# A change to a kernel

A Trainium2 kernel in Tile. Each change is traced through the code before it is run; then its result is given, and at the end why.

## The inputs

From the reference program:

~~~python
kernel_name = 'mk_gnn_preln_d1_gnn_r8_07dfc9'
def setup_inputs(seed: int=0):
    np.random.seed(seed)
    _w = jnp.asarray
    def _rec_inputs():
        import jax
        import jax.numpy as jnp
        _gk = jax.random.key(seed)
        x = -8.776e-05 + 1 * jax.random.normal(jax.random.fold_in(_gk, 1), (2500, 256), jnp.float32)
        src = jax.random.randint(jax.random.fold_in(_gk, 2), (80000,), 0, 2500, jnp.int32)
        dst = jax.random.randint(jax.random.fold_in(_gk, 3), (80000,), 0, 2500, jnp.int32)
        _o = jnp.argsort(dst, stable=True)
        src = src[_o]
        dst = dst[_o]
        return (x, src, dst)
    x, src, dst = _rec_inputs()
    def _L0_gnn_setup():
        import jax, jax.numpy as jnp
        import numpy as np
        N = 2500
        E = 40000
        DIN = 256
        DOUT = 256
        L = 3
        def _edge_conv(x, src, dst, W, b):
            xi = x[dst]
            xj = x[src]
            m = jnp.concatenate([xi, xj - xi], axis=-1) @ W + b
            s = jax.ops.segment_sum(m, dst, num_segments=N)
            cnt = jax.ops.segment_sum(jnp.ones((dst.shape[0],), m.dtype), dst, num_segments=N)
            return s / jnp.maximum(cnt, 1.0)[:, None]
        key = jax.random.key(seed)
        ks = jax.random.split(key, 4 + 2 * L)
        x = jax.random.normal(ks[0], (N, DIN), dtype=jnp.float32)
        edge_index = jax.random.randint(ks[1], (2, E), 0, N, dtype=jnp.int64)
        scale = 0.05
        inp = {'x': x, 'edge_index': edge_index}
        din = DIN
        for l in range(L):
            inp[f'W{l}'] = jax.random.normal(ks[2 + l], (2 * din, DOUT), dtype=jnp.float32) * scale
            inp[f'b{l}'] = jnp.zeros((DOUT,), dtype=jnp.float32)
            din = DOUT
        cat_dim = DIN + L * DOUT
        inp['Wf'] = jax.random.normal(ks[2 + L], (cat_dim, DOUT), dtype=jnp.float32) * scale
        inp['bf'] = jnp.zeros((DOUT,), dtype=jnp.float32)
        return inp
    _L0_gnn_all = _L0_gnn_setup()
    _L0_gnn_in = {k: v for k, v in _L0_gnn_all.items() if k in ('W0', 'b0', 'W1', 'b1', 'W2', 'b2', 'Wf', 'bf')}
    del _L0_gnn_all
    return {'x': x, 'src': src, 'dst': dst, 'L0_gnn_W0': _L0_gnn_in['W0'], 'L0_gnn_b0': _L0_gnn_in['b0'], 'L0_gnn_W1': _L0_gnn_in['W1'], 'L0_gnn_b1': _L0_gnn_in['b1'], 'L0_gnn_W2': _L0_gnn_in['W2'], 'L0_gnn_b2': _L0_gnn_in['b2'], 'L0_gnn_Wf': _L0_gnn_in['Wf'], 'L0_gnn_bf': _L0_gnn_in['bf']}
~~~

## The kernel

This version passes the check below. Parts that the changes do not touch are left out, as marked.

~~~python
from contextlib import ExitStack
import concourse.bass as bass
import concourse.tile as tile
from concourse import mybir
from concourse.masks import make_identity
from concourse._compat import with_exitstack
F32 = mybir.dt.float32
I32 = mybir.dt.int32
AF = mybir.ActivationFunctionType
OP = mybir.AluOpType
PSUM = bass.MemoryType.PSUM
DRAM = bass.MemoryType.DRAM
@with_exitstack
def general(ctx: ExitStack, tc: tile.TileContext, x, src, dst, Ws, bs, Wf, bf, out):
    nc = tc.nc
    P = 128
    N, D = x.shape
    E = src.shape[0]
    NT = (N + P - 1) // P
    NP = NT * P
    LAST = N - (NT - 1) * P
    L = len(Ws)
    DC = D // P
    NCH = E // P
    J = 5
    NB = NCH // J
    EB = J * P
    G = 512
    NG = NP // G
    TG = G // P
    KL = 5
    CELLS = NP * NP
    BIG = 4096.0
    assert E == NCH * P and NCH == NB * J and NP % G == 0 and NT % KL == 0 and EB < BIG
    assert CELLS + EB < 2 ** 24
    const = ctx.enter_context(tc.tile_pool(name="const", bufs=1))
    dram = ctx.enter_context(tc.tile_pool(name="dram", bufs=1, space=DRAM))
    ps_big = ctx.enter_context(tc.tile_pool(name="ps_big", bufs=2, space=PSUM))
    ps_one = ctx.enter_context(tc.tile_pool(name="ps_one", bufs=1, space=PSUM))
    ps_mix = ctx.enter_context(tc.tile_pool(name="ps_mix", bufs=2, space=PSUM))
    work = ctx.enter_context(tc.tile_pool(name="work", bufs=2))
    at = dram.tile([CELLS + EB, 1], F32, name="at")
    build = ctx.enter_context(ExitStack())
    bpool = build.enter_context(tc.tile_pool(name="build", bufs=1))
    bwork = build.enter_context(tc.tile_pool(name="bwork", bufs=3))
    src_i = bpool.tile([P, NCH], I32, name="src_i")
    dst_i = bpool.tile([P, NCH], I32, name="dst_i")
    nc.sync.dma_start(src_i, src.rearrange("(p c) -> p c", p=P))
    nc.scalar.dma_start(dst_i, dst.rearrange("(p c) -> p c", p=P))
    ZW = 5120
    zeros = bpool.tile([P, ZW], F32, name="zeros")
# ... lines 52 to 56 left out
    ident = const.tile([P, P], F32, name="ident")
    make_identity(nc, ident)
    ones = const.tile([P, 1], F32, name="ones")
    nc.vector.memset(ones, 1.0)
    acc = const.tile([P, NT, D], F32, name="acc")
# ... lines 62 to 67 left out
    def row_of(v, name):
        t = const.tile([P, D], F32, name=name)
        nc.scalar.dma_start(t, bass.AP(tensor=v.tensor, offset=v.offset, ap=[[0, P], [1, D]]))
        return t
    wf_sb = const.tile([P, (L + 1) * DC, D], F32, name="wf_sb")
# ... lines 73 to 75 left out
    for l in range(L):
        w = const.tile([P, 2 * DC, D], F32, name=f"w{l}")
# ... lines 78 to 80 left out
    order = bpool.tile([P, EB], I32, name="order")
    nc.gpsimd.iota(order, pattern=[[1, EB]], base=0, channel_multiplier=-1)
    spare_i = bpool.tile([P, J], I32, name="spare_i")
    nc.gpsimd.iota(spare_i, pattern=[[P, J]], base=CELLS, channel_multiplier=1)
    spare = bpool.tile([P, J], F32, name="spare")
    nc.vector.tensor_copy(spare, spare_i)
    weight = bpool.tile([P, J, EB], F32, name="weight")
# ... lines 88 to 90 left out
    key = bpool.tile([P, NCH], F32, name="key")
    nc.vector.scalar_tensor_tensor(key, src_i, float(NP), dst_i, op0=OP.mult, op1=OP.add)
    past = bpool.tile([P, NB, J], F32, name="past")
# ... lines 94 to 97 left out
    def behind(d):
        for o in latest:
            tc.add_manual_dep(d.ins, o.ins.name,
                              mybir.DependencyInfo(mybir.DependencyClass.Sync, mybir.DependencyReason.DATA),
                              reason="the same cells")
    def count_block(b):
        row = ps_big.tile([P, 2, G], F32, name="big").rearrange("p a n -> p (a n)")
# ... lines 105 to 107 left out
        found = bwork.tile([P, J], F32, name="found")
        for j in range(J):
            c = b * J + j
            junk = bwork.tile([P, EB], F32, name="junk", bufs=1)
            nc.vector.scalar_tensor_tensor(junk, row[:, :EB], key[:, c:c + 1], weight[:, j, :],
                                           op0=OP.is_equal, op1=OP.mult, accum_out=found[:, j:j + 1])
        cell = bwork.tile([P, J], F32, name="cell")
        nc.vector.scalar_tensor_tensor(cell, found, BIG, past[:, b, :], op0=OP.is_lt, op1=OP.mult)
        cell_i = bwork.tile([P, J], I32, name="cell_i")
# ... lines 117 to 127 left out
    h = [const.tile([P, NT, D], F32, name=f"h{i}") for i in range(2)]
    hT = const.tile([P, DC, NP], F32, name="hT")
    def take(l, t):
        ht = h[l % 2][:, t, :]
        pt = ps_one.tile([P, DC, P], F32, name="pt")
# ... lines 133 to 135 left out
        pf = ps_one.tile([P, D], F32, name="pf")
# ... lines 137 to 143 left out
    def normalize(t):
        stats = work.tile([P, 6], F32, name="stats")
        nc.vector.bn_stats(stats, acc[:, t, :])
        mv = work.tile([P, 2], F32, name="mv")
        nc.vector.bn_aggr(mv, stats)
        rs = work.tile([P, 1], F32, name="rs")
        nc.vector.tensor_scalar(rs, mv[:, 1:2], 1e-5, None, op0=OP.add)
        nc.scalar.activation(rs, rs, AF.Sqrt)
        nc.vector.reciprocal(rs, rs)
        n = work.tile([P, D], F32, name="n")
        nc.vector.tensor_scalar(n, acc[:, t, :], mv[:, 0:1], rs, op0=OP.subtract, op1=OP.mult)
        nc.scalar.activation(h[0][:, t, :], n, AF.Relu)
        nc.vector.tensor_add(acc[:, t, :], acc[:, t, :], bf_sb)
    wd = [const.tile([P, DC, D], F32, name=f"wd{l}") for l in range(L)]
# ... lines 158 to 167 left out
    stream = ctx.enter_context(tc.tile_pool(name="stream", bufs=4))
    some = const.tile([P, NT], F32, name="some")
    share = const.tile([P, NT], F32, name="share")
    def group(l, g):
        hl, hn = h[l % 2], h[(l + 1) % 2]
        pa = ps_big.tile([P, 2, G], F32, name="big")
        if l == 0:
            total = work.tile([P, G], F32, name="total")
        for q in range(0, NT, KL):
            a = stream.tile([P, KL, G], F32, name="a")
# ... lines 178 to 187 left out
        agg = work.tile([P, DC, G], F32, name="agg")
        nc.vector.tensor_copy(agg[:, 0, :], pa[:, 0, :])
        nc.scalar.copy(agg[:, 1, :], pa[:, 1, :])
        if l == 0:
            pc = ps_one.tile([P, D], F32, name="pf")
# ... lines 193 to 198 left out
        for s in range(TG):
            t = g * TG + s
            pm = ps_mix.tile([P, 2, D], F32, name="pm")
# ... lines 202 to 207 left out
            m = work.tile([P, D], F32, name="m")
# ... lines 209 to 218 left out
    def __init__(self, tc, engine):
        self.tc, self.engine = tc, engine
    def __getattr__(self, name):
        call = getattr(self.engine, name)
        def ordered(*args, **kwargs):
            return self.tc.keep_in_program_order(call(*args, **kwargs))
        return ordered
DONE = object()
def run(it):
    for _ in it:
        pass
def weave(one, n_one, two, n_two):
    i = j = 0
    while one is not None or two is not None:
        if two is None or (one is not None and i * n_two <= j * n_one):
            if next(one, DONE) is DONE:
                one = None
            i += 1
        else:
            if next(two, DONE) is DONE:
                two = None
            j += 1
def chain(*its):
    for it in its:
        yield from it
@with_exitstack
def by_windows(ctx: ExitStack, tc: tile.TileContext, x, src, dst, Ws, bs, Wf, bf, out, missing):
    nc = tc.nc
    PE, DVE, ACT, POOL, SP = nc.tensor, nc.vector, nc.scalar, nc.gpsimd, nc.sync
    DVEo, POOLo, ACTo, SPo = (InOrder(tc, e) for e in (DVE, POOL, ACT, SP))
    P = 128
    N, D = x.shape
    E = src.shape[0]
    NT = (N + P - 1) // P
    NP = NT * P
    LAST = N - (NT - 1) * P
    L = len(Ws)
    DC = D // P
    R = E // P
    W = 6
    CH = 2
    S = 8
    CAP = CH * P
    NW = (N + W - 1) // W
    NV = NW * W
    WG = (NW + P - 1) // P
    NB = NT * W
    BW = 4
    GWS = []
    while sum(GWS) < NW:
        GWS.append(min(84, NW - sum(GWS)))
    G = max(GWS) * W
    NG = len(GWS)
    FAR = 1024.0
    PAD = 96
    assert NP * FAR < 2 ** 24 and W <= S and NT * S <= 256
    MORE = 4 - R % 4
    HR = (R + MORE) // 2
# ... lines 277 to 279 left out
    const = ctx.enter_context(tc.tile_pool(name="const", bufs=1))
    dram = ctx.enter_context(tc.tile_pool(name="wdram", bufs=1, space=DRAM))
    ps_agg = ctx.enter_context(tc.tile_pool(name="ps_agg", bufs=2, space=PSUM))
    ps = ctx.enter_context(tc.tile_pool(name="ps", bufs=4, space=PSUM))
    wpool = ctx.enter_context(tc.tile_pool(name="wpool", bufs=2))
    hot = ctx.enter_context(tc.tile_pool(name="hot", bufs=2))
    def bank():
        return ps.tile([P, 512], F32, name="bank")
    def two_banks():
        return ps_agg.tile([P, DC, 512], F32, name="pa")
    acc = const.tile([P, NT, D], F32, name="acc")
    hT = const.tile([P, DC, NP], F32, name="hT")
    zh = const.tile([P, NT, D], F32R, name="zh")
    zl = const.tile([P, NT, D], F32R, name="zl")
    key_m = const.tile([P, NW, CH, 4], BF16, name="key_m")
    key_n = const.tile([P, NW, CH, 4], BF16, name="key_n")
    away = const.tile([P, WG, CAP], BF16, name="away")
    cnt = const.tile([P, NP], BF16, name="cnt")
    share = const.tile([P, NT], F32, name="share")
    brow = const.tile([P, L, D], F32, name="brow")
    bf_sb = const.tile([P, D], F32, name="bf_sb")
    ident = const.tile([P, P], F32, name="ident")
    ones = const.tile([P, 1], F32, name="ones")
    ones_b = const.tile([1, 1], BF16, name="ones_b")
    ident_b = const.tile([P, P], BF16, name="ident_b")
    iota_m = const.tile([P, P], BF16, name="iota_m")
    iota_n = const.tile([P, NB], BF16, name="iota_n")
    deg = const.tile([P, WG, W], F32, name="deg")
    gsum = const.tile([P, WG, W + 2], F32, name="gsum")
    nc_ = const.tile([P, W + 2], F32, name="nc_")
    deg_b = const.tile([P, WG, W], BF16, name="deg_b")
    lim = const.tile([P, WG], F32, name="lim")
    a_dram = [dram.tile([P, NT, G], F32, name=f"a_dram{g}") for g in range(NG)]
    apools = [ctx.enter_context(tc.tile_pool(name="apool0", bufs=1))]
    pre = ctx.enter_context(ExitStack())
    pp = pre.enter_context(tc.tile_pool(name="pre", bufs=1))
    pw = pre.enter_context(tc.tile_pool(name="prework", bufs=2))
    dst_rows = dst.rearrange("(p c) -> p c", p=P)
    dst_i = pp.tile([P, R], I32, name="dst_i")
    SP.dma_start(dst_i, dst_rows)
    next_i = pp.tile([P, 1], I32, name="next_i")
# ... lines 321 to 323 left out
    def load_x(queue, a, b):
        queue.dma_start(acc[:, a:min(b, NT - 1), :], xr[:, a:min(b, NT - 1), :])
        if b == NT:
            queue.dma_start(acc[:LAST, NT - 1, :], x[(NT - 1) * P:N, :])
    batches = [(0, 2), (2, 6), (6, 8), (8, 14), (14, NT)]
    chunks = [(0, 2), (2, 6), (6, 12), (12, NT)]
    load_x(ACT, *chunks[0])
    load_x(SP, *chunks[1])
    load_x(ACT, *chunks[2])
    ws = [None] * L
    wfs = [None] * (L + 1)
    def load_wb(l, queue=SP):
        ws[l] = wpool.tile([P, DC, D], F32, name="wt"), wpool.tile([P, DC, D], F32, name="wb")
        queue.dma_start(ws[l][1], Ws[l][D:2 * D, :].rearrange("(c p) d -> p c d", p=P))
    def load_wt(l, queue=SP):
        queue.dma_start(ws[l][0], Ws[l][0:D, :].rearrange("(c p) d -> p c d", p=P))
    def load_wf(l, queue=SP):
        wfs[l] = wpool.tile([P, DC, D], F32, name="wf")
        queue.dma_start(wfs[l], Wf[l * D:(l + 1) * D, :].rearrange("(c p) d -> p c d", p=P))
    load_wb(0)
    load_x(SP, *chunks[3])
    lim_i = pp.tile([P, WG], I32, name="lim_i")
    POOLo.iota(lim_i, pattern=[[P * W, WG]], base=0, channel_multiplier=W)
    limr_i = pp.tile([P, WG * P], I32, name="limr_i")
    POOLo.iota(limr_i, pattern=[[W, WG * P]], base=0, channel_multiplier=0)
    row_i = pp.tile([P, MORE], I32, name="row_i")
    POOLo.iota(row_i, pattern=[[0, MORE]], base=-P, channel_multiplier=1)
    make_identity(nc, ident)
    im_i = pp.tile([P, NT * S], I32, name="im_i")
    POOL.iota(im_i, pattern=[[1, NT * S]], base=0, channel_multiplier=0)
    POOL.memset(brow, 0.0)
    nc_i = pp.tile([P, W + 2], I32, name="nc_i")
    POOL.iota(nc_i, pattern=[[-1, W + 2]], base=1, channel_multiplier=0)
    for l in range(L):
        SP.dma_start(brow[PAD:PAD + 1, l, :], bs[l].rearrange("(o d) -> o d", o=1))
    DVE.memset(ones, 1.0)
    DVE.memset(ones_b, 1.0)
    DVE.memset(cnt[:, NV:], 0.0)
    POOL.tensor_copy(ident_b, ident)
    warm = pp.tile([P, 1], F32, name="warm")
    ACT.activation(warm, ones, AF.Sqrt)
    limr = pp.tile([P, WG * P], F32, name="limr")
    first = pp.tile([P, 1], F32, name="first")
    after = pp.tile([P, 1], F32, name="after")
    behind = pp.tile([P, WG * P], F32, name="behind")
    pick = pp.tile([P, WG * P], F32R, name="pick")
    dst_r = pp.tile([P, R + MORE], F32R, name="dst_r")
    base = pp.tile([P, WG], F32, name="base")
    start_f = pp.tile([P, WG], F32, name="start_f")
    start_i = pp.tile([P, WG], I32, name="start_i")
# ... lines 374 to 376 left out
    def pick_rows():
        DVEo.tensor_copy(lim, lim_i)
        DVEo.tensor_copy(limr, limr_i)
        DVEo.memset(after, float(2 ** 20))
        DVEo.tensor_copy(dst_r[:, :MORE], row_i)
        ACTo.copy(dst_r[:, MORE:], dst_i)
        DVEo.tensor_copy(first, dst_i[:, 0:1])
        DVEo.memset(first[0:1], -1.0)
        DVEo.tensor_copy(after[:P - 1], next_i[:P - 1])
        DVEo.tensor_scalar(behind, limr, after, None, op0=OP.is_gt)
        DVEo.scalar_tensor_tensor(pick, limr, first, behind, op0=OP.is_gt, op1=OP.subtract)
    def search(i):
        pr = two_banks()
        for o in range(2):
            PE.matmul(pr[:, o, :HR], pick[:, i * P:(i + 1) * P], dst_r[:, o * HR:(o + 1) * HR], start=True, stop=True)
        junk = pp.tile([P, 2, HR], BF16, name="junk1")
        DVEo.tensor_scalar(junk, pr[:, :, :HR], lim[:, i:i + 1], None, op0=OP.is_lt, op1=OP.add,
                           accum_out=base[:, i:i + 1])
        DVEo.scalar_tensor_tensor(start_f[:, i:i + 1], pr[:, 0, 0:1], float(R), base[:, i:i + 1],
                                  op0=OP.mult, op1=OP.add)
        DVEo.tensor_scalar(start_f[:, i:i + 1], start_f[:, i:i + 1], float(P * R - MORE), 0.0, op0=OP.add, op1=OP.max)
        DVEo.tensor_scalar(start_i[:, i:i + 1], start_f[:, i:i + 1], float(E - CAP), None, op0=OP.min)
    def get_edges(i):
        es = pp.tile([P, CAP], I32, name=f"es{i}")
        ed = pp.tile([P, CAP], I32, name=f"ed{i}")
        for t, of in ((ed, dst_e), (es, src_e)):
            POOLo.indirect_dma_start(
                out=t, out_offset=None, in_=of,
                in_offset=bass.IndirectOffsetOnAxis(ap=start_i[:, i:i + 1], axis=0))
        edges[i] = es, ed
    def keys(i):
        n = min(P, NW - i * P)
        es, ed = edges[i]
        DVE.tensor_scalar(away[:, i, :], ed, lim[:, i:i + 1], None, op0=OP.subtract)
        lo_i = pw.tile([P, CAP], I32, name="lo_i")
        DVE.tensor_scalar(lo_i, es, P - 1, None, op0=OP.bitwise_and)
        km = pw.tile([P, CAP], F32, name="km")
        ACT.copy(km, lo_i)
        hi_i = pw.tile([P, CAP], I32, name="hi_i")
        DVE.tensor_scalar(hi_i, es, ~(P - 1), 4, op0=OP.bitwise_and, op1=OP.logical_shift_right)
        near = pw.tile([P, CAP], F32, name="near")
        DVE.tensor_scalar(near, away[:, i, :], 0.0, float(W - 1), op0=OP.max, op1=OP.min)
        kn = pw.tile([P, CAP], F32, name="kn")
        DVE.scalar_tensor_tensor(kn, near, FAR, hi_i, op0=OP.mult, op1=OP.add)
        DVE.scalar_tensor_tensor(kn, away[:, i, :], 1.0 - FAR, kn, op0=OP.mult, op1=OP.add)
        yield
        pt = bank()
        for q, k in enumerate((km, kn)):
            for j in range(CH):
                PE.transpose(pt[:, q * CAP + j * P:q * CAP + (j + 1) * P], k[:, j * P:(j + 1) * P], ident)
        for q, to in enumerate((key_m, key_n)):
            ACT.copy(to[:, i * P:i * P + n, :, :].rearrange("p n j r -> p j n r"),
                     pt[:, q * CAP:(q + 1) * CAP].rearrange("p (j n) -> p j n", j=CH)[:, :, :n]
                     .unsqueeze(3).to_broadcast([P, CH, n, 4]))
        yield
    def degrees(i):
        for q in range(W + 2):
            junk = hot.tile([P, CAP], BF16, name="junk2")
            ACT.activation(junk, away[:, i, :], AF.Relu, bias=nc_[:, q:q + 1], accum_out=gsum[:, i, q:q + 1])
            if q % 2:
                yield
        DVE.scalar_tensor_tensor(deg[:, i, :], gsum[:, i, 1:W + 1], -2.0, gsum[:, i, 0:W], op0=OP.mult, op1=OP.add)
        DVE.tensor_add(deg[:, i, :], deg[:, i, :], gsum[:, i, 2:W + 2])
        DVE.tensor_copy(deg_b[:, i, :], deg[:, i, :])
        for w0 in range(0, min(P, NW - i * P), P // 2):
            n = min(P // 2, NW - i * P - w0)
            pc = bank()
            for c in range(W):
                PE.matmul(pc[:, :n * W].rearrange("p (w c) -> p w c", c=W)[:, :, c],
                          deg_b[:, i, c:c + 1].to_broadcast([P, P]), ident_b[:, w0:w0 + n], start=True, stop=True)
            ACT.copy(cnt[:, (i * P + w0) * W:(i * P + w0 + n) * W], pc[:, :n * W])
            yield
    def shares():
        cnt_n = bank()
        for t in range(NT):
            PE.matmul(cnt_n[:, t:t + 1], cnt[0:1, t * P:(t + 1) * P], ones_b, start=True, stop=True)
        found = hot.tile([P, 1], F32, name="found")
        DVE.reduce_sum(found, deg.rearrange("p i c -> p (i c)"), axis=mybir.AxisListType.X)
        pf = bank()
        PE.matmul(pf[0:1, 0:1], found, ones, start=True, stop=True)
        DVE.tensor_scalar(missing, pf[0:1, 0:1], float(E), None, op0=OP.not_equal)
        yield
        some = hot.tile([P, NT], F32, name="some")
        DVE.tensor_scalar(share, cnt_n[:, :NT], 1.0, None, op0=OP.max)
        DVE.reciprocal(share, share)
        DVE.tensor_scalar(some, cnt_n[:, :NT], 1.0, None, op0=OP.min)
        DVE.tensor_mul(share, share, some)
        yield
    mv = pp.tile([P, NT, 2], F32, name="mv")
    rs = pp.tile([P, NT], F32, name="rs")
    off = pp.tile([P, NT], F32, name="off")
    def stats(b):
        t0, t1 = batches[b]
        sts = {}
        for t in range(t0, t1 + 1):
            if t < t1:
                sts[t] = pw.tile([P, 6], F32, name="st", bufs=3)
                DVEo.bn_stats(sts[t], acc[:, t, :])
            if t > t0:
                DVEo.bn_aggr(mv[:, t - 1, :], sts[t - 1])
        DVEo.tensor_scalar(rs[:, t0:t1], mv[:, t0:t1, 1], 1e-5, None, op0=OP.add)
        ACT.activation(rs[:, t0:t1], rs[:, t0:t1], AF.Sqrt)
    def scales(b):
        t0, t1 = batches[b]
        DVEo.reciprocal(rs[:, t0:t1], rs[:, t0:t1])
        DVEo.scalar_tensor_tensor(off[:, t0:t1], mv[:, t0:t1, 0], -1.0, rs[:, t0:t1], op0=OP.mult, op1=OP.mult)
    def turn(q):
        pt = two_banks()
        for i in range(2):
            t = 2 * q + i
            h0 = pw.tile([P, D], F32, name="h0")
            if i and q >= 2:
                POOLo.tensor_scalar(h0, acc[:, t, :], rs[:, t:t + 1], off[:, t:t + 1], op0=OP.mult, op1=OP.add)
            else:
                ACT.activation(h0, acc[:, t, :], AF.Identity, bias=off[:, t:t + 1], scale=rs[:, t:t + 1])
            for c in range(DC):
                PE.transpose(pt[:, i, c * P:(c + 1) * P], h0[:, c * P:(c + 1) * P], ident)
        ACT.activation(hT[:, :, 2 * q * P:(2 * q + 2) * P].rearrange("p c (i n) -> p i c n", i=2),
                       pt[:, :, :D].rearrange("p i (c n) -> p i c n", c=DC), AF.Relu)
    def nodes_split(l, t):
        pz = bank()
        for c in range(DC):
            PE.matmul(pz[:, :D], hT[:, c, t * P:(t + 1) * P], ws[l][1][:, c, :],
                      start=(c == 0), stop=(c == DC - 1))
        sc = share[:, t:t + 1]
        if t == NT - 1:
            zf = hot.tile([P, D], F32, name="zf")
            if l:
                DVE.scalar_tensor_tensor(zf, pz[:, :D], sc, brow[:, l, :], op0=OP.mult, op1=OP.add)
            else:
                DVE.tensor_add(zf, pz[:, :D], brow[:, l, :])
            ACT.copy(zh[:, t, :], zf)
            DVE.tensor_sub(zl[:, t, :], zf, zh[:, t, :].bitcast(F32))
        elif l:
            ACT.activation(zh[:, t, :], pz[:, :D], AF.Copy, scale=sc)
            DVE.scalar_tensor_tensor(zl[:, t, :], pz[:, :D], sc, zh[:, t, :].bitcast(F32),
                                     op0=OP.mult, op1=OP.subtract)
    def first_split(t, n):
        pz = bank()
        for i in range(n):
            for c in range(DC):
                PE.matmul(pz[:, i * D:(i + 1) * D], hT[:, c, (t + i) * P:(t + i + 1) * P], ws[0][1][:, c, :],
                          start=(c == 0), stop=(c == DC - 1))
        ACT.copy(zh[:, t:t + n, :], pz[:, :n * D].rearrange("p (i d) -> p i d", i=n))
        DVE.tensor_sub(zl[:, t:t + n, :], pz[:, :n * D].rearrange("p (i d) -> p i d", i=n),
                       zh[:, t:t + n, :].bitcast(F32))
    def first_final(t, n):
        po = bank()
        for i in range(n):
            for c in range(DC):
                PE.matmul(po[:, i * D:(i + 1) * D], hT[:, c, (t + i) * P:(t + i + 1) * P], wfs[0][:, c, :],
                          start=(c == 0), stop=(c == DC - 1))
        ACT.copy(acc[:, t:t + n, :], po[:, :n * D].rearrange("p (i d) -> p i d", i=n))
    def add_x(t):
        n = P if t < NT - 1 else LAST
        xb = hot.tile([P, D], F32, name="zf")
        POOL.dma_start(xb[:n], x[t * P:t * P + n, :])
        POOL.tensor_add(xb[:n], xb[:n], bf_sb[:n])
        POOL.tensor_add(acc[:n, t, :], acc[:n, t, :], xb[:n])
    def final(l, t):
        po = bank()
        for c in range(DC):
            PE.matmul(po[:, :D], hT[:, c, t * P:(t + 1) * P], wfs[l][:, c, :],
                      start=(c == 0), stop=(c == DC - 1))
        DVE.scalar_tensor_tensor(acc[:, t, :], po[:, :D], share[:, t:t + 1], acc[:, t, :], op0=OP.mult, op1=OP.add)
        if l == L:
            n = P if t < NT - 1 else LAST
            SP.dma_start(out[t * P:t * P + n, :], acc[:n, t, :])
    def group_of(g):
        return sum(GWS[:g]) * W, GWS[g] * W
    def touched(g):
        c0, n = group_of(g)
        return [t for t in range(NT) if (t + 1) * P > c0 and t * P < c0 + n]
    def new_a(g):
        return apools[g % 2].tile([P, NT, G], F32R, name="a")
    def build(g, a, DVE=DVE):
        c0, n = group_of(g)
        w0, nw = sum(GWS[:g]), GWS[g]
        for s in range(0, nw, BW):
            nb = min(BW, nw - s)
            ws_ = slice(w0 + s, w0 + s + nb)
            one_m = hot.tile([P, BW * CH, P], BF16, name="one_m")
            one_n = hot.tile([P, BW * CH, NB], BF16, name="one_n")
            k = nb * CH
            for one, iota, keys_, m in ((one_m, iota_m, key_m, P), (one_n, iota_n, key_n, NB)):
                DVE.tensor_tensor(
                    one[:, :k, :].rearrange("p k (m r) -> p k m r", r=4),
                    iota.rearrange("p (m r) -> p m r", r=4).unsqueeze(1).to_broadcast([P, k, m // 4, 4]),
                    keys_[:, ws_, :, :].rearrange("p w j r -> p (w j) r").unsqueeze(2).to_broadcast([P, k, m // 4, 4]),
                    op=OP.is_equal)
            pb = bank()
            for w in range(nb):
                for j in range(CH):
                    PE.matmul(pb[:, w * NB:(w + 1) * NB], one_m[:, w * CH + j, :], one_n[:, w * CH + j, :],
                              start=(j == 0), stop=(j == CH - 1))
            ACT.copy(
                a[:, :, s * W:(s + nb) * W].rearrange("p t (w c) -> p t w c", c=W),
                pb[:, :nb * NB].rearrange("p (w t c) -> p t w c", w=nb, c=W))
            yield
    def finish(g, a):
        c0, n = group_of(g)
        POOL.tensor_copy(a[PAD:PAD + 1, NT - 1, :n], cnt[PAD:PAD + 1, c0:c0 + n])
        SP.dma_start(a_dram[g][:, :, :n], a[:, :, :n].bitcast(F32))
        yield
    def load_a(g):
        a = new_a(g)
        n = group_of(g)[1]
        SP.dma_start(a[:, :, :n].bitcast(F32), a_dram[g][:, :, :n])
        return a
    def by_count(g):
        c0, n = group_of(g)
        for o in range(DC):
            DVEo.tensor_mul(hT[:, o, c0:c0 + n], hT[:, o, c0:c0 + n], cnt[:, c0:c0 + n])
    def layer(l, g, a, between=()):
        c0, n = group_of(g)
        pa = two_banks()
        for k in range(NT):
            for o in range(DC):
                for z in (zh, zl):
                    PE.matmul(pa[:, o, :n], z[:, k, o * P:(o + 1) * P], a[:, k, :n],
                              start=(k == 0 and z is zh), stop=False)
            yield
            if k == NT // 2:
                yield from between
        for o in range(DC):
            for c in range(DC):
                PE.matmul(pa[:, o, :n], ws[l][0][:, c, o * P:(o + 1) * P], hT[:, c, c0:c0 + n],
                          start=False, stop=(c == DC - 1))
        yield
        ACT.activation(hT[:, :, c0:c0 + n], pa[:, :, :n], AF.Relu)
    pick_rows()
    stats(0)
    search(0)
    get_edges(0)
    stats(1)
    scales(0)
    turn(0)
    DVEo.tensor_copy(iota_m, im_i[:, :P])
    DVEo.tensor_copy(iota_n.rearrange("p (t c) -> p t c", c=W), im_i.rearrange("p (t c) -> p t c", c=S)[:, :, :W])
    DVEo.tensor_copy(nc_, nc_i)
    stats(2)
    scales(1)
    turn(1)
    load_wt(0, ACTo)
    load_wf(0, ACTo)
    turn(2)
    first_split(0, 2)
    stats(3)
    scales(2)
    run(keys(0))
    turn(3)
    first_split(2, 2)
    for i in range(1, WG):
        search(i)
    scales(3)
    stats(4)
    turn(4)
    first_split(4, 2)
    scales(4)
    def rest_of_nodes():
        for q in range(5, NT // 2):
            turn(q)
            if q == 6:
                for i in range(1, WG):
                    get_edges(i)
            yield
            first_split(2 * q - 4, 2)
            yield
        first_split(NT - 4, 2)
        yield
        first_split(NT - 2, 1)
        nodes_split(0, NT - 1)
        yield
        for t in range(0, NT, 2):
            first_final(t, 2)
            yield
    def more_edges():
        for i in range(1, WG):
            yield from keys(i)
    def counted(g):
        by_count(g)
        yield
    def later_loads():
        load_wb(1, SPo)
        load_wt(1, SPo)
        load_wf(1, SPo)
        SPo.dma_start(bf_sb, bass.AP(tensor=bf.tensor, offset=bf.offset, ap=[[0, P], [1, D]]))
        yield
    a = new_a(0)
    weave(build(0, a), 21, rest_of_nodes(), 22)
    DVEo.tensor_sub(ws[0][0], ws[0][0], ws[0][1])
    run(more_edges())
    pre.close()
    apools.append(ctx.enter_context(tc.tile_pool(name="apool1", bufs=1)))
    held = None
    for g in range(NG):
        if g + 1 < NG:
            a1 = new_a(g + 1)
            one = chain(build(g + 1, a1, DVEo), finish(g + 1, a1))
            if g == 0:
                one = chain(degrees(0), finish(0, a), later_loads(), degrees(1), one)
            elif g < 3:
                one = chain(degrees(g + 1), one)
            weave(one, 28 if g < 3 else 22, layer(0, g, a, counted(g)), 22)
            held, a = a, a1
        else:
            weave(shares(), 2, layer(0, g, a, counted(g)), 22)
    DVEo.tensor_sub(ws[1][0], ws[1][0], ws[1][1])
    tiles = {NG - 1: a, NG - 2: held}
    for l in range(1, L):
# ... lines 687 to 711 left out
def gnn_kernel(tc: tile.TileContext, x, src, dst, Ws, bs, Wf, bf, out):
    nc = tc.nc
    with tc.tile_pool(name="flag", bufs=1) as flag:
        missing = flag.tile([1, 1], I32, name="missing")
        by_windows(tc, x, src, dst, Ws, bs, Wf, bf, out, missing)
        again = nc.values_load(missing, min_val=0, max_val=1)
        with tc.If(again > 0):
            general(tc, x, src, dst, Ws, bs, Wf, bf, out)
_LAYERS = 3
_INS = ["x", "src", "dst"] + [f"L0_gnn_{n}{l}" for l in range(_LAYERS) for n in "Wb"] + ["L0_gnn_Wf", "L0_gnn_bf"]
def kernel(**inputs):
# ... lines 723 to 729 left out
    for name in _INS:
        a = _np.ascontiguousarray(inputs[name])
        arrays[f"in_{name}_dram"] = a
        aps[name] = nc.dram_tensor(f"in_{name}_dram", a.shape, _mybir.dt.from_np(a.dtype), kind="ExternalInput").ap()
    shape = tuple(inputs["x"].shape)
    out = nc.dram_tensor("out_0_dram", shape, _mybir.dt.float32, kind="ExternalOutput").ap()
# ... lines 736 to 742 left out
~~~

## The check

Each version is built for the chip and then run in the instruction-level simulator with its race detector on. The run must end, and the outputs must be finite and agree with the reference within bounds. A version can fail by a data race, a semaphore race, a deadlock, NaN or inf, wrong values, a read of memory that it has not written, or a refusal by the build. The simulator fills memory that was never written with NaN and refuses most reads of bytes that still belong to an earlier tile. Tile gives a tile its slot at its first write; tiles of one tag take their slots in the order in which the code first writes them, while other ready work may be reordered; a deadlock over slots is found when the kernel is built. The race detector takes semaphore waits and drains, with what follows from them, as order. Queue order serves between TensorE's matmuls and transposes, except in the row-tile case below; on another engine it does not order a compute instruction's write after an earlier compute instruction's read, whatever the distance. It also counts as data races, when nothing orders them, two engines on one PSUM bank and 32-partition quadrant, reads included; two matmuls from different row tiles of one tiling mode into one bank and quadrant; and two Pool instructions in which different Q7 cores both read or both write the same 16 partitions, the cores being counted from each operand's start partition. A wait on an engine's compute instruction covers its earlier compute instructions. Most reads of SBUF or PSUM bytes last written under another tensor's name are refused, padding included.

## Change 1, to the kernel above

~~~diff
--- before.py
+++ after.py
@@ -245,7 +245,7 @@
 def by_windows(ctx: ExitStack, tc: tile.TileContext, x, src, dst, Ws, bs, Wf, bf, out, missing):
     nc = tc.nc
     PE, DVE, ACT, POOL, SP = nc.tensor, nc.vector, nc.scalar, nc.gpsimd, nc.sync
-    DVEo, POOLo, ACTo, SPo = (InOrder(tc, e) for e in (DVE, POOL, ACT, SP))
+    PEo, DVEo, POOLo, ACTo, SPo = (InOrder(tc, e) for e in (PE, DVE, POOL, ACT, SP))
     P = 128
     N, D = x.shape
     E = src.shape[0]
@@ -325,7 +325,7 @@
         queue.dma_start(acc[:, a:min(b, NT - 1), :], xr[:, a:min(b, NT - 1), :])
         if b == NT:
             queue.dma_start(acc[:LAST, NT - 1, :], x[(NT - 1) * P:N, :])
-    batches = [(0, 2), (2, 6), (6, 8), (8, 14), (14, NT)]
+    batches = [(0, 2), (2, 6), (6, 10), (10, 14), (14, NT)]
     chunks = [(0, 2), (2, 6), (6, 12), (12, NT)]
     load_x(ACT, *chunks[0])
     load_x(SP, *chunks[1])
@@ -361,7 +361,13 @@
     DVE.memset(cnt[:, NV:], 0.0)
     POOL.tensor_copy(ident_b, ident)
     warm = pp.tile([P, 1], F32, name="warm")
-    ACT.activation(warm, ones, AF.Sqrt)
+    ACTo.activation(warm, ones, AF.Sqrt)
+    idle = pp.tile([P, 512], BF16, name="idle")
+    DVE.memset(idle, 0.0)
+    def keep_warm(n):
+        pi = bank()
+        for _ in range(n):
+            PEo.matmul(pi, idle[:, :P], idle, start=True, stop=True)
     limr = pp.tile([P, WG * P], F32, name="limr")
     first = pp.tile([P, 1], F32, name="first")
     after = pp.tile([P, 1], F32, name="after")
@@ -385,10 +391,13 @@
         DVEo.tensor_copy(after[:P - 1], next_i[:P - 1])
         DVEo.tensor_scalar(behind, limr, after, None, op0=OP.is_gt)
         DVEo.scalar_tensor_tensor(pick, limr, first, behind, op0=OP.is_gt, op1=OP.subtract)
+    picked = [None] * WG
+    def picks(i):
+        pr = picked[i] = two_banks()
+        for o in range(2):
+            PEo.matmul(pr[:, o, :HR], pick[:, i * P:(i + 1) * P], dst_r[:, o * HR:(o + 1) * HR], start=True, stop=True)
     def search(i):
-        pr = two_banks()
-        for o in range(2):
-            PE.matmul(pr[:, o, :HR], pick[:, i * P:(i + 1) * P], dst_r[:, o * HR:(o + 1) * HR], start=True, stop=True)
+        pr = picked[i]
         junk = pp.tile([P, 2, HR], BF16, name="junk1")
         DVEo.tensor_scalar(junk, pr[:, :, :HR], lim[:, i:i + 1], None, op0=OP.is_lt, op1=OP.add,
                            accum_out=base[:, i:i + 1])
@@ -407,60 +416,60 @@
     def keys(i):
         n = min(P, NW - i * P)
         es, ed = edges[i]
-        DVE.tensor_scalar(away[:, i, :], ed, lim[:, i:i + 1], None, op0=OP.subtract)
+        DVEo.tensor_scalar(away[:, i, :], ed, lim[:, i:i + 1], None, op0=OP.subtract)
         lo_i = pw.tile([P, CAP], I32, name="lo_i")
-        DVE.tensor_scalar(lo_i, es, P - 1, None, op0=OP.bitwise_and)
+        DVEo.tensor_scalar(lo_i, es, P - 1, None, op0=OP.bitwise_and)
         km = pw.tile([P, CAP], F32, name="km")
-        ACT.copy(km, lo_i)
+        ACTo.copy(km, lo_i)
         hi_i = pw.tile([P, CAP], I32, name="hi_i")
-        DVE.tensor_scalar(hi_i, es, ~(P - 1), 4, op0=OP.bitwise_and, op1=OP.logical_shift_right)
+        DVEo.tensor_scalar(hi_i, es, ~(P - 1), 4, op0=OP.bitwise_and, op1=OP.logical_shift_right)
         near = pw.tile([P, CAP], F32, name="near")
-        DVE.tensor_scalar(near, away[:, i, :], 0.0, float(W - 1), op0=OP.max, op1=OP.min)
+        DVEo.tensor_scalar(near, away[:, i, :], 0.0, float(W - 1), op0=OP.max, op1=OP.min)
         kn = pw.tile([P, CAP], F32, name="kn")
-        DVE.scalar_tensor_tensor(kn, near, FAR, hi_i, op0=OP.mult, op1=OP.add)
-        DVE.scalar_tensor_tensor(kn, away[:, i, :], 1.0 - FAR, kn, op0=OP.mult, op1=OP.add)
+        DVEo.scalar_tensor_tensor(kn, near, FAR, hi_i, op0=OP.mult, op1=OP.add)
+        DVEo.scalar_tensor_tensor(kn, away[:, i, :], 1.0 - FAR, kn, op0=OP.mult, op1=OP.add)
         yield
         pt = bank()
         for q, k in enumerate((km, kn)):
             for j in range(CH):
-                PE.transpose(pt[:, q * CAP + j * P:q * CAP + (j + 1) * P], k[:, j * P:(j + 1) * P], ident)
+                PEo.transpose(pt[:, q * CAP + j * P:q * CAP + (j + 1) * P], k[:, j * P:(j + 1) * P], ident)
         for q, to in enumerate((key_m, key_n)):
-            ACT.copy(to[:, i * P:i * P + n, :, :].rearrange("p n j r -> p j n r"),
+            ACTo.copy(to[:, i * P:i * P + n, :, :].rearrange("p n j r -> p j n r"),
                      pt[:, q * CAP:(q + 1) * CAP].rearrange("p (j n) -> p j n", j=CH)[:, :, :n]
                      .unsqueeze(3).to_broadcast([P, CH, n, 4]))
         yield
     def degrees(i):
         for q in range(W + 2):
             junk = hot.tile([P, CAP], BF16, name="junk2")
-            ACT.activation(junk, away[:, i, :], AF.Relu, bias=nc_[:, q:q + 1], accum_out=gsum[:, i, q:q + 1])
+            ACTo.activation(junk, away[:, i, :], AF.Relu, bias=nc_[:, q:q + 1], accum_out=gsum[:, i, q:q + 1])
             if q % 2:
                 yield
-        DVE.scalar_tensor_tensor(deg[:, i, :], gsum[:, i, 1:W + 1], -2.0, gsum[:, i, 0:W], op0=OP.mult, op1=OP.add)
-        DVE.tensor_add(deg[:, i, :], deg[:, i, :], gsum[:, i, 2:W + 2])
-        DVE.tensor_copy(deg_b[:, i, :], deg[:, i, :])
+        DVEo.scalar_tensor_tensor(deg[:, i, :], gsum[:, i, 1:W + 1], -2.0, gsum[:, i, 0:W], op0=OP.mult, op1=OP.add)
+        DVEo.tensor_add(deg[:, i, :], deg[:, i, :], gsum[:, i, 2:W + 2])
+        DVEo.tensor_copy(deg_b[:, i, :], deg[:, i, :])
         for w0 in range(0, min(P, NW - i * P), P // 2):
             n = min(P // 2, NW - i * P - w0)
             pc = bank()
             for c in range(W):
-                PE.matmul(pc[:, :n * W].rearrange("p (w c) -> p w c", c=W)[:, :, c],
+                PEo.matmul(pc[:, :n * W].rearrange("p (w c) -> p w c", c=W)[:, :, c],
                           deg_b[:, i, c:c + 1].to_broadcast([P, P]), ident_b[:, w0:w0 + n], start=True, stop=True)
-            ACT.copy(cnt[:, (i * P + w0) * W:(i * P + w0 + n) * W], pc[:, :n * W])
+            ACTo.copy(cnt[:, (i * P + w0) * W:(i * P + w0 + n) * W], pc[:, :n * W])
             yield
     def shares():
         cnt_n = bank()
         for t in range(NT):
-            PE.matmul(cnt_n[:, t:t + 1], cnt[0:1, t * P:(t + 1) * P], ones_b, start=True, stop=True)
+            PEo.matmul(cnt_n[:, t:t + 1], cnt[0:1, t * P:(t + 1) * P], ones_b, start=True, stop=True)
         found = hot.tile([P, 1], F32, name="found")
-        DVE.reduce_sum(found, deg.rearrange("p i c -> p (i c)"), axis=mybir.AxisListType.X)
+        DVEo.reduce_sum(found, deg.rearrange("p i c -> p (i c)"), axis=mybir.AxisListType.X)
         pf = bank()
-        PE.matmul(pf[0:1, 0:1], found, ones, start=True, stop=True)
-        DVE.tensor_scalar(missing, pf[0:1, 0:1], float(E), None, op0=OP.not_equal)
+        PEo.matmul(pf[0:1, 0:1], found, ones, start=True, stop=True)
+        DVEo.tensor_scalar(missing, pf[0:1, 0:1], float(E), None, op0=OP.not_equal)
         yield
         some = hot.tile([P, NT], F32, name="some")
-        DVE.tensor_scalar(share, cnt_n[:, :NT], 1.0, None, op0=OP.max)
-        DVE.reciprocal(share, share)
-        DVE.tensor_scalar(some, cnt_n[:, :NT], 1.0, None, op0=OP.min)
-        DVE.tensor_mul(share, share, some)
+        DVEo.tensor_scalar(share, cnt_n[:, :NT], 1.0, None, op0=OP.max)
+        DVEo.reciprocal(share, share)
+        DVEo.tensor_scalar(some, cnt_n[:, :NT], 1.0, None, op0=OP.min)
+        DVEo.tensor_mul(share, share, some)
         yield
     mv = pp.tile([P, NT, 2], F32, name="mv")
     rs = pp.tile([P, NT], F32, name="rs")
@@ -475,24 +484,46 @@
             if t > t0:
                 DVEo.bn_aggr(mv[:, t - 1, :], sts[t - 1])
         DVEo.tensor_scalar(rs[:, t0:t1], mv[:, t0:t1, 1], 1e-5, None, op0=OP.add)
-        ACT.activation(rs[:, t0:t1], rs[:, t0:t1], AF.Sqrt)
+        ACTo.activation(rs[:, t0:t1], rs[:, t0:t1], AF.Sqrt)
     def scales(b):
         t0, t1 = batches[b]
         DVEo.reciprocal(rs[:, t0:t1], rs[:, t0:t1])
         DVEo.scalar_tensor_tensor(off[:, t0:t1], mv[:, t0:t1, 0], -1.0, rs[:, t0:t1], op0=OP.mult, op1=OP.mult)
+    def normalize(q, pool=True):
+        for t in (2 * q, 2 * q + 1):
+            h = acc[:, t, :]
+            if pool and t % 2:
+                POOLo.tensor_scalar(h, h, rs[:, t:t + 1], off[:, t:t + 1], op0=OP.mult, op1=OP.add)
+            else:
+                ACTo.activation(h, h, AF.Identity, bias=off[:, t:t + 1], scale=rs[:, t:t + 1])
     def turn(q):
         pt = two_banks()
         for i in range(2):
+            for c in range(DC):
+                PEo.transpose(pt[:, i, c * P:(c + 1) * P], acc[:, 2 * q + i, c * P:(c + 1) * P], ident)
+        ACTo.activation(hT[:, :, 2 * q * P:(2 * q + 2) * P].rearrange("p c (i n) -> p i c n", i=2),
+                        pt[:, :, :D].rearrange("p i (c n) -> p i c n", c=DC), AF.Relu)
+    def product(q, w):
+        pz = bank()
+        for i in range(2):
             t = 2 * q + i
-            h0 = pw.tile([P, D], F32, name="h0")
-            if i and q >= 2:
-                POOLo.tensor_scalar(h0, acc[:, t, :], rs[:, t:t + 1], off[:, t:t + 1], op0=OP.mult, op1=OP.add)
-            else:
-                ACT.activation(h0, acc[:, t, :], AF.Identity, bias=off[:, t:t + 1], scale=rs[:, t:t + 1])
             for c in range(DC):
-                PE.transpose(pt[:, i, c * P:(c + 1) * P], h0[:, c * P:(c + 1) * P], ident)
-        ACT.activation(hT[:, :, 2 * q * P:(2 * q + 2) * P].rearrange("p c (i n) -> p i c n", i=2),
-                       pt[:, :, :D].rearrange("p i (c n) -> p i c n", c=DC), AF.Relu)
+                PEo.matmul(pz[:, i * D:(i + 1) * D], hT[:, c, t * P:(t + 1) * P], w[:, c, :],
+                           start=(c == 0), stop=(c == DC - 1))
+        return pz[:, :DC * D].rearrange("p (i d) -> p i d", i=2)
+    def first_split(q, pz):
+        n = 2 if q < NT // 2 - 1 else 1
+        t = 2 * q
+        ACTo.copy(zh[:, t:t + n, :], pz[:, :n, :])
+        if n == 1:
+            zf = hot.tile([P, D], F32, name="zf")
+            DVEo.tensor_add(zf, pz[:, 1, :], brow[:, 0, :])
+            ACTo.copy(zh[:, t + 1, :], zf)
+        DVEo.tensor_sub(zl[:, t:t + n, :], pz[:, :n, :], zh[:, t:t + n, :].bitcast(F32))
+        if n == 1:
+            DVEo.tensor_sub(zl[:, t + 1, :], zf, zh[:, t + 1, :].bitcast(F32))
+    def first_final(q, po):
+        ACTo.copy(acc[:, 2 * q:2 * q + 2, :], po)
     def nodes_split(l, t):
         pz = bank()
         for c in range(DC):
@@ -501,32 +532,13 @@
         sc = share[:, t:t + 1]
         if t == NT - 1:
             zf = hot.tile([P, D], F32, name="zf")
-            if l:
-                DVE.scalar_tensor_tensor(zf, pz[:, :D], sc, brow[:, l, :], op0=OP.mult, op1=OP.add)
-            else:
-                DVE.tensor_add(zf, pz[:, :D], brow[:, l, :])
+            DVE.scalar_tensor_tensor(zf, pz[:, :D], sc, brow[:, l, :], op0=OP.mult, op1=OP.add)
             ACT.copy(zh[:, t, :], zf)
             DVE.tensor_sub(zl[:, t, :], zf, zh[:, t, :].bitcast(F32))
-        elif l:
+        else:
             ACT.activation(zh[:, t, :], pz[:, :D], AF.Copy, scale=sc)
             DVE.scalar_tensor_tensor(zl[:, t, :], pz[:, :D], sc, zh[:, t, :].bitcast(F32),
                                      op0=OP.mult, op1=OP.subtract)
-    def first_split(t, n):
-        pz = bank()
-        for i in range(n):
-            for c in range(DC):
-                PE.matmul(pz[:, i * D:(i + 1) * D], hT[:, c, (t + i) * P:(t + i + 1) * P], ws[0][1][:, c, :],
-                          start=(c == 0), stop=(c == DC - 1))
-        ACT.copy(zh[:, t:t + n, :], pz[:, :n * D].rearrange("p (i d) -> p i d", i=n))
-        DVE.tensor_sub(zl[:, t:t + n, :], pz[:, :n * D].rearrange("p (i d) -> p i d", i=n),
-                       zh[:, t:t + n, :].bitcast(F32))
-    def first_final(t, n):
-        po = bank()
-        for i in range(n):
-            for c in range(DC):
-                PE.matmul(po[:, i * D:(i + 1) * D], hT[:, c, (t + i) * P:(t + i + 1) * P], wfs[0][:, c, :],
-                          start=(c == 0), stop=(c == DC - 1))
-        ACT.copy(acc[:, t:t + n, :], po[:, :n * D].rearrange("p (i d) -> p i d", i=n))
     def add_x(t):
         n = P if t < NT - 1 else LAST
         xb = hot.tile([P, D], F32, name="zf")
@@ -549,7 +561,7 @@
         return [t for t in range(NT) if (t + 1) * P > c0 and t * P < c0 + n]
     def new_a(g):
         return apools[g % 2].tile([P, NT, G], F32R, name="a")
-    def build(g, a, DVE=DVE):
+    def build(g, a):
         c0, n = group_of(g)
         w0, nw = sum(GWS[:g]), GWS[g]
         for s in range(0, nw, BW):
@@ -559,7 +571,7 @@
             one_n = hot.tile([P, BW * CH, NB], BF16, name="one_n")
             k = nb * CH
             for one, iota, keys_, m in ((one_m, iota_m, key_m, P), (one_n, iota_n, key_n, NB)):
-                DVE.tensor_tensor(
+                DVEo.tensor_tensor(
                     one[:, :k, :].rearrange("p k (m r) -> p k m r", r=4),
                     iota.rearrange("p (m r) -> p m r", r=4).unsqueeze(1).to_broadcast([P, k, m // 4, 4]),
                     keys_[:, ws_, :, :].rearrange("p w j r -> p (w j) r").unsqueeze(2).to_broadcast([P, k, m // 4, 4]),
@@ -567,15 +579,15 @@
             pb = bank()
             for w in range(nb):
                 for j in range(CH):
-                    PE.matmul(pb[:, w * NB:(w + 1) * NB], one_m[:, w * CH + j, :], one_n[:, w * CH + j, :],
+                    PEo.matmul(pb[:, w * NB:(w + 1) * NB], one_m[:, w * CH + j, :], one_n[:, w * CH + j, :],
                               start=(j == 0), stop=(j == CH - 1))
-            ACT.copy(
+            ACTo.copy(
                 a[:, :, s * W:(s + nb) * W].rearrange("p t (w c) -> p t w c", c=W),
                 pb[:, :nb * NB].rearrange("p (w t c) -> p t w c", w=nb, c=W))
             yield
     def finish(g, a):
         c0, n = group_of(g)
-        POOL.tensor_copy(a[PAD:PAD + 1, NT - 1, :n], cnt[PAD:PAD + 1, c0:c0 + n])
+        POOLo.tensor_copy(a[PAD:PAD + 1, NT - 1, :n], cnt[PAD:PAD + 1, c0:c0 + n])
         SP.dma_start(a_dram[g][:, :, :n], a[:, :, :n].bitcast(F32))
         yield
     def load_a(g):
@@ -587,7 +599,7 @@
         c0, n = group_of(g)
         for o in range(DC):
             DVEo.tensor_mul(hT[:, o, c0:c0 + n], hT[:, o, c0:c0 + n], cnt[:, c0:c0 + n])
-    def layer(l, g, a, between=()):
+    def layer(l, g, a, between=(), PE=PE, ACT=ACT):
         c0, n = group_of(g)
         pa = two_banks()
         for k in range(NT):
@@ -604,83 +616,105 @@
                           start=False, stop=(c == DC - 1))
         yield
         ACT.activation(hT[:, :, c0:c0 + n], pa[:, :, :n], AF.Relu)
+    keep_warm(8)
     pick_rows()
+    picks(0)
     stats(0)
     search(0)
     get_edges(0)
+    keep_warm(6)
+    scales(0)
+    normalize(0, False)
     stats(1)
-    scales(0)
     turn(0)
+    scales(1)
+    normalize(1, False)
+    normalize(2)
     DVEo.tensor_copy(iota_m, im_i[:, :P])
     DVEo.tensor_copy(iota_n.rearrange("p (t c) -> p t c", c=W), im_i.rearrange("p (t c) -> p t c", c=S)[:, :, :W])
     DVEo.tensor_copy(nc_, nc_i)
     stats(2)
-    scales(1)
     turn(1)
+    scales(2)
+    normalize(3)
     load_wt(0, ACTo)
     load_wf(0, ACTo)
-    turn(2)
-    first_split(0, 2)
-    stats(3)
-    scales(2)
-    run(keys(0))
-    turn(3)
-    first_split(2, 2)
-    for i in range(1, WG):
-        search(i)
-    scales(3)
-    stats(4)
-    turn(4)
-    first_split(4, 2)
-    scales(4)
-    def rest_of_nodes():
-        for q in range(5, NT // 2):
-            turn(q)
-            if q == 6:
-                for i in range(1, WG):
-                    get_edges(i)
-            yield
-            first_split(2 * q - 4, 2)
-            yield
-        first_split(NT - 4, 2)
-        yield
-        first_split(NT - 2, 1)
-        nodes_split(0, NT - 1)
-        yield
-        for t in range(0, NT, 2):
-            first_final(t, 2)
-            yield
-    def more_edges():
-        for i in range(1, WG):
-            yield from keys(i)
-    def counted(g):
-        by_count(g)
-        yield
+    a = new_a(0)
+    first_build = build(0, a)
+    key = chain(*(keys(i) for i in range(WG)))
+    pz = {}
+    def later(r):
+        if r == 2:
+            stats(3)
+        elif r == 3:
+            next(key)
+            scales(3)
+        elif r == 4:
+            next(key)
+            stats(4)
+        elif r == 5:
+            scales(4)
+        if r >= 5:
+            next(first_build)
+    def more(r):
+        if 6 <= r < 6 + WG - 1:
+            picks(r - 5)
+        if r >= 6:
+            next(first_build)
+        if 6 <= r < 6 + WG - 1:
+            search(r - 5)
+            get_edges(r - 5)
+    Q = NT // 2
+    for r in range(2, Q + 3):
+        if 4 <= r + 2 < Q:
+            normalize(r + 2)
+        if r >= 3:
+            first_split(r - 3, pz.pop(r - 3))
+        if r < Q:
+            turn(r)
+        later(r)
+        if r - 2 < Q:
+            pz[r - 2] = product(r - 2, ws[0][1])
+        more(r)
+    DVEo.tensor_sub(ws[0][0], ws[0][0], ws[0][1])
+    count = degrees(0)
+    for q in range(Q + 1):
+        if q < Q:
+            pz[q] = product(q, wfs[0])
+        next(first_build, None)
+        if q:
+            first_final(q - 1, pz.pop(q - 1))
+        next(key, None)
+        next(count, None)
+    run(chain(first_build, key, count))
+    pre.close()
+    apools.append(ctx.enter_context(tc.tile_pool(name="apool1", bufs=1)))
     def later_loads():
         load_wb(1, SPo)
         load_wt(1, SPo)
         load_wf(1, SPo)
         SPo.dma_start(bf_sb, bass.AP(tensor=bf.tensor, offset=bf.offset, ap=[[0, P], [1, D]]))
         yield
-    a = new_a(0)
-    weave(build(0, a), 21, rest_of_nodes(), 22)
-    DVEo.tensor_sub(ws[0][0], ws[0][0], ws[0][1])
-    run(more_edges())
-    pre.close()
-    apools.append(ctx.enter_context(tc.tile_pool(name="apool1", bufs=1)))
+    def counted(g):
+        by_count(g)
+        yield
     held = None
+    run(finish(0, a))
     for g in range(NG):
+        this = layer(0, g, a, counted(g), PEo, ACTo)
         if g + 1 < NG:
             a1 = new_a(g + 1)
-            one = chain(build(g + 1, a1, DVEo), finish(g + 1, a1))
+            one = build(g + 1, a1)
+            next(one)
+            next(one)
             if g == 0:
-                one = chain(degrees(0), finish(0, a), later_loads(), degrees(1), one)
+                one = chain(later_loads(), degrees(1), one)
             elif g < 3:
                 one = chain(degrees(g + 1), one)
-            weave(one, 28 if g < 3 else 22, layer(0, g, a, counted(g)), 22)
+            weave(chain(one, finish(g + 1, a1)), 27 if g < 3 else 20, this, 22)
             held, a = a, a1
         else:
-            weave(shares(), 2, layer(0, g, a, counted(g)), 22)
+            weave(shares(), 2, this, 22)
     DVEo.tensor_sub(ws[1][0], ws[1][0], ws[1][1])
     tiles = {NG - 1: a, NG - 2: held}
     for l in range(1, L):
~~~

### Trace

1. The hunks, in order.
- `PEo` is added, an `InOrder` wrapper on TensorE.
- `batches` becomes (0,2),(2,6),(6,10),(10,14),(14,20).
- `idle` ([128,512] BF16, pool `pp`) and `keep_warm` are added. `keep_warm` uses a `bank` slot in PSUM.
- `search` is split into `picks` (a `pa` slot) and `search`.
- `keys`, `degrees`, `shares`, `build` and `finish` use the in-order engines.
- `h0` goes. `normalize` rewrites `acc` in place from `rs` and `off`.
- `turn` transposes `acc`. `product`, `first_split` and `first_final` pass `bank` tiles through the dict `pz`.
- `nodes_split` loses its l == 0 arms.
- `layer` takes PE and ACT as arguments.
- The driver becomes a hand-made pipeline over r, then one over q, then the group loop, with `finish(0, a)` run before it.

2. Sizes. N = 2500 gives NT = 20 and NP = 2560. NW = 417, WG = 4, GWS = 84,84,84,84,81, NG = 5, G = 504, Q = 10. R = 625, MORE = 3, HR = 314.

3. `keep_warm`. `DVE.memset(idle, 0.0)` writes all of `idle` before either call. The output `pi` is 512 fp32 columns, one bank, and both operands are BF16. Each matmul is its own group with start=True. Nothing reads `pi`, so its slot is released after its last matmul. Space: `idle` adds 1024 bytes per partition and two `h0` buffers of 1024 bytes leave, so the prelude does not grow.

4. `picks` and `search`. Is `picked[i]` set before it is read? For i = 0, `picks(0)` precedes `search(0)`. For i = 1..3, `more(6..8)` calls `picks(r - 5)`, then `search(r - 5)`, then `get_edges(r - 5)`. At most one `turn` tile is live beside a `picks` tile, and `pa` has two slots. The order agrees, and each edge list exists before the later keys need it.

5. Generator counts. `first_build` has 21 yields. `later` advances it at r = 5..12 (8) and `more` at r = 6..12 (7), 15 in all, so the bare `next` never meets StopIteration. `key` is advanced at r = 3 (the DVE part of `keys(0)`) and r = 4 (transposes, and copies into `key_m` and `key_n`). `build` starts at r = 5 and reads windows 0..83, which `keys(0)` has written. The remainder is guarded by `next(..., None)` and `run(chain(...))`.

6. `pz`. `product(r-2)` fills keys 0..9 at r = 2..11, and `first_split(r-3)` pops 0..9 at r = 3..12. In the second loop q = 0..9 fills and q = 1..10 pops. At r = 2, `product(0)` reads `hT` from `turn(0)`, already issued. The last split handles tile 18 from `pz[:, 0]` and tile 19 through `zf`; both `zl` parts are written.

7. Bank slots in the q loop. Product q is held past product q+1 and one more build bank. Between them come at most a build, a key and a count bank. Could that starve four slots? The build, key and count banks are each drained by ACT copies written before product q+1 in program order. Slots come from a free pool, so product q+1 and the next build find a released slot without needing product q's drain. No cycle forms.

8. `normalize` against `scales`. The reads are `rs[:, t:t + 1]` and `off[:, t:t + 1]`. The only writer of `off` is `scales(b)`, over columns t0..t1-1. It is also what turns `rs` from a square root into its reciprocal.
- Before the loop: `scales(0)` covers 0..1, then `normalize(0)` uses 0,1. `scales(1)` covers 2..5, then `normalize(1)` and `normalize(2)` use 2..5. `scales(2)` covers 6..9, then `normalize(3)` uses 6,7.
- r = 2: `normalize(4)` uses 8,9, which are covered. `later(2)` issues `stats(3)` for 10..13.
- r = 3: the first statement of the trip is `normalize(r + 2)`, that is q = 5, t = 10 and 11. Has `scales(3)` been issued? It stands in `later(3)`, after `normalize`, `first_split` and `turn` of the same trip.

So tile 10 runs `ACTo.activation(h, h, AF.Identity, bias=off[:, 10:11], scale=rs[:, 10:11])` with `off[:, 10:11]` written by nobody. Tile 11 does the same on Pool with `off[:, 11:12]`.

9. Could the scheduler put `scales(3)` first? Dependencies follow the order in which the code writes the accesses. The later write of `off[:, 10:14]` becomes a write after the read, and it waits for `normalize(5)`. Reordering cannot supply the value. Nothing else fills `off`: there is no memset of it in the printed lines, and lines 374 to 376, left out, come before `off = pp.tile(...)`, so they cannot write it. The suspicion follows through to a failure.

10. The second occurrence. r = 4: `normalize(6)` uses 12,13, now covered by `scales(3)`. `later(4)` issues `stats(4)`. r = 5: `normalize(7)` uses 14,15, while `scales(4)` stands in `later(5)`, later in that trip. The fault repeats. r = 6 and 7 use 16..19, which are covered. Even with the bytes of `off` set, `rs` would be a square root in place of its reciprocal for tiles 10, 11, 14 and 15.

11. In-place `acc`. `stats(b)` reads each tile before `normalize` changes it. `turn` reads it afterwards, and `first_final` overwrites it after all turns. `add_x` takes x from DRAM again, so the raw values are not needed.

12. Counts for the rows. `degrees(0)` writes cnt columns 0..767 before `finish(0, a)` reads 0..503. `finish(1)` reads 504..1007 after `degrees(1)`, which reaches 1535. `finish(2)` reads to 1511, `finish(3)` reads to 2015 after `degrees(2)`, and `finish(4)` follows `degrees(3)`. `counted(0)` reads 0..503. All are covered.

13. Pool and TensorE forms. `POOLo.tensor_scalar` works in SBUF on operands that all start at partition 0, so each Q7 core stays with its own 16. `product` writes two 256-column groups in one bank one after the other, each with its own start; the first is complete before the second clears bits, and the bits do not carry data.

14. Weighing. The printed lines show no space fault, slot cycle or unordered pair. The certain fault is at r = 3: `normalize(5)` reads columns 10 and 11 of `off` before any write, on every schedule. The memory holds the NaN fill, and the fault can be named as a never-written read. The read comes first. Forecast: failure by a read of memory that was never written, with NaN as the alternative naming.

Verdict before the run: it reads memory that it has not written, or goes out of bounds (chance of passing: 4 in 100).

### Result

The version read memory that it had not written, or went out of bounds.

~~~text
RuntimeError: Attempt to read data for sbuf tensor off_162 (id: 51) accessed memory that's uninitialized
~~~

## Trying a fix

Steps 8 to 10 found it. The message's `off_162` is the tile `off`, unwritten at columns 10 and 11 when `normalize(5)` reads them. A repair must issue `scales(3)` before trip 3 and `scales(4)` before trip 5; placing each beside its `stats` supplies both.

~~~diff
--- before.py
+++ after.py
@@ -647,11 +647,10 @@
         if r == 2:
             stats(3)
+            scales(3)
         elif r == 3:
             next(key)
-            scales(3)
         elif r == 4:
             next(key)
             stats(4)
-        elif r == 5:
             scales(4)
         if r >= 5:
~~~

Columns 10..13 of `off` and `rs` are then final at the end of trip 2, and 14..19 at the end of trip 4, before `normalize(5)` and `normalize(7)`. No tile, slot or generator step is added. DVE waits sooner on the square root, which precedes it in program order, so no cycle forms. What remains is a fault that this early stop hid, in the group loop; the counts of the trace make that unlikely. Chance of passing: 88 in 100.

The patched version passed the check.

The pass bears out the cause and the cure taken as a whole: each batch's `off` and reciprocal `rs` now precede their readers; neither half was run alone, and the patched version was not run on a chip. It gives up the one-trip gap between `stats` and `scales` for batches 3 and 4. "must issue `scales(3)` before trip 3" is too strong: ahead of `normalize(5)` in that trip is enough. Moving the `normalize` call below `later(r)` is another place to mend by the order of the calls; it was not run.

## Why change 1 failed

The bytes that an activation takes as bias or scale must be written before it reads them, and dependencies follow the order of the code, so a later write cannot feed an earlier read. The rule on unwritten memory is the one stated with the check. Before the change every `scales(b)` was called before the first `turn(q)` that used its columns.

A chip would be harmed too (not run): the code gives tiles 10, 11, 14 and 15 whatever bytes `off` holds as bias and a square root instead of its reciprocal as scale.

The trace in hindsight. The forecast before the run was right. Step 8 decided it by setting the tiles of `normalize(r + 2)` against the columns that `scales(b)` had covered; step 9 excluded reordering, and step 10 found the second occurrence, which the patched version mends as well. The recount of window groups, 21 yields, 8 plus 7 advances, `pz` keys, batch columns and `cnt` ranges agrees with the code. Step 9 touched left-out lines but closed them by their position before `off` is created. Step 7's slot argument leaned on Tile's allocation; the failing version did build, and so did the patched one. The patched version's pass shows that, with both occurrences mended, this check found no further fault for these inputs.

To carry over. When straight-line calls become a software pipeline that consumes ahead (`normalize(r + 2)`), list for each trip the tile columns consumed and the batch whose producer has already been called, including the order inside the trip.
